# Start spacing of the per-group attention work that runs behind the second graph convolution

A Trainium2 kernel in Tile, reviewed for correctness before it was run.

## The reference

~~~python
import numpy as np
import jax
import jax.numpy as jnp
def _softmax(x, axis=-1):
    return jax.nn.softmax(x, axis=axis)
def _gelu(x):
    return jax.nn.gelu(x, approximate=True)
def _silu(x):
    return jax.nn.silu(x)
def _sigmoid(x):
    return jax.nn.sigmoid(x)
def _layernorm(x, axis=-1, eps=1e-05):
    m = jnp.mean(x, axis=axis, keepdims=True)
    v = jnp.var(x, axis=axis, keepdims=True)
    return (x - m) / jnp.sqrt(v + eps)
def _scatter_add(tgt, idx, src, axis=0):
    return tgt.at[idx].add(src)
def _segment_sum(src, seg, n):
    return jax.ops.segment_sum(src, seg, n)
kernel_name = 'mk_gnn_preln_d2_gnn_r8_c30648'
def setup_inputs(seed: int=0):
    np.random.seed(seed)
    _w = jnp.asarray
    def _rec_inputs():
        import jax
        import jax.numpy as jnp
        _gk = jax.random.key(seed)
        x = -0.0003713 + 1 * jax.random.normal(jax.random.fold_in(_gk, 1), (12500, 256), jnp.float32)
        src = jax.random.randint(jax.random.fold_in(_gk, 2), (200000,), 0, 12500, jnp.int32)
        dst = jax.random.randint(jax.random.fold_in(_gk, 3), (200000,), 0, 12500, jnp.int32)
        _o = jnp.argsort(dst, stable=True)
        src = src[_o]
        dst = dst[_o]
        return (x, src, dst)
    x, src, dst = _rec_inputs()
    def _L0_gnn_setup():
        import jax, jax.numpy as jnp
        import numpy as np
        N_NODES = 6250
        N_EDGES = 100000
        D_IN = 256
        D_H = 256
        def _gcn_conv(x, W, b, src, dst, n):
            h = x @ W
            ones = jnp.ones(src.shape[0], dtype=x.dtype)
            deg = jax.ops.segment_sum(ones, dst, num_segments=n)
            dinv = jnp.where(deg > 0, jax.lax.rsqrt(deg), 0.0)
            norm = dinv[src] * dinv[dst]
            msgs = h[src] * norm[:, None]
            out = jax.ops.segment_sum(msgs, dst, num_segments=n)
            return out + b
        key = jax.random.key(seed)
        ks = jax.random.split(key, 10)
        s = 1.0 / np.sqrt(D_H)
        x = jax.random.normal(ks[0], (N_NODES, D_IN), dtype=jnp.float32)
        edge_index = jax.random.randint(ks[1], (2, N_EDGES), 0, N_NODES, dtype=jnp.int64)
        return {'x': x, 'edge_index': edge_index, 'W_pre': jax.random.normal(ks[2], (D_IN, D_H), dtype=jnp.float32) * s, 'b_pre': jnp.zeros((D_H,), dtype=jnp.float32), 'W1': jax.random.normal(ks[3], (D_H, D_H), dtype=jnp.float32) * s, 'b1': jnp.zeros((D_H,), dtype=jnp.float32), 'W2': jax.random.normal(ks[4], (D_H, D_H), dtype=jnp.float32) * s, 'b2': jnp.zeros((D_H,), dtype=jnp.float32), 'W_post': jax.random.normal(ks[5], (D_H, D_H), dtype=jnp.float32) * s, 'b_post': jnp.zeros((D_H,), dtype=jnp.float32)}
    _L0_gnn_all = _L0_gnn_setup()
    _L0_gnn_in = {k: v for k, v in _L0_gnn_all.items() if k in ('W_pre', 'b_pre', 'W1', 'b1', 'W2', 'b2', 'W_post', 'b_post')}
    del _L0_gnn_all
    def _L1_gnn_setup():
        import jax, jax.numpy as jnp
        import numpy as np
        N, IN_CH, HEADS, OUT_CH, E = (6250, 256, 4, 64, 100000)
        key = jax.random.key(seed)
        k1, k2, k3, k4, k5 = jax.random.split(key, 5)
        x = jax.random.normal(k1, (N, IN_CH), dtype=jnp.float32)
        edge_index = jax.random.randint(k2, (2, E), 0, N, dtype=jnp.int64)
        bw = float(np.sqrt(6.0 / (IN_CH + HEADS * OUT_CH)))
        ba = float(np.sqrt(6.0 / (HEADS + OUT_CH)))
        weight = jax.random.uniform(k3, (IN_CH, HEADS * OUT_CH), jnp.float32, -bw, bw)
        attn_l = jax.random.uniform(k4, (HEADS, OUT_CH), jnp.float32, -ba, ba)
        attn_r = jax.random.uniform(k5, (HEADS, OUT_CH), jnp.float32, -ba, ba)
        return {'x': x, 'edge_index': edge_index, 'weight': weight, 'attn_l': attn_l, 'attn_r': attn_r}
    _L1_gnn_all = _L1_gnn_setup()
    _L1_gnn_in = {k: v for k, v in _L1_gnn_all.items() if k in ('weight', 'attn_l', 'attn_r')}
    del _L1_gnn_all
    return {'x': x, 'src': src, 'dst': dst, 'L0_gnn_W_pre': _L0_gnn_in['W_pre'], 'L0_gnn_b_pre': _L0_gnn_in['b_pre'], 'L0_gnn_W1': _L0_gnn_in['W1'], 'L0_gnn_b1': _L0_gnn_in['b1'], 'L0_gnn_W2': _L0_gnn_in['W2'], 'L0_gnn_b2': _L0_gnn_in['b2'], 'L0_gnn_W_post': _L0_gnn_in['W_post'], 'L0_gnn_b_post': _L0_gnn_in['b_post'], 'L1_gnn_weight': _L1_gnn_in['weight'], 'L1_gnn_attn_l': _L1_gnn_in['attn_l'], 'L1_gnn_attn_r': _L1_gnn_in['attn_r']}
def reference(x, src, dst, L0_gnn_W_pre, L0_gnn_b_pre, L0_gnn_W1, L0_gnn_b1, L0_gnn_W2, L0_gnn_b2, L0_gnn_W_post, L0_gnn_b_post, L1_gnn_weight, L1_gnn_attn_l, L1_gnn_attn_r):
    import jax
    import jax.numpy as jnp
    def _L0_gnn_ref(x, edge_index, W_pre, b_pre, W1, b1, W2, b2, W_post, b_post):
        import jax, jax.numpy as jnp
        import numpy as np
        N_NODES = 6250
        N_EDGES = 100000
        D_IN = 256
        D_H = 256
        def _gcn_conv(x, W, b, src, dst, n):
            h = x @ W
            ones = jnp.ones(src.shape[0], dtype=x.dtype)
            deg = jax.ops.segment_sum(ones, dst, num_segments=n)
            dinv = jnp.where(deg > 0, jax.lax.rsqrt(deg), 0.0)
            norm = dinv[src] * dinv[dst]
            msgs = h[src] * norm[:, None]
            out = jax.ops.segment_sum(msgs, dst, num_segments=n)
            return out + b
        n = x.shape[0]
        loops = jnp.arange(n, dtype=edge_index.dtype)
        src = jnp.concatenate([edge_index[0], loops])
        dst = jnp.concatenate([edge_index[1], loops])
        h = x @ W_pre + b_pre
        h = _gcn_conv(h, W1, b1, src, dst, n)
        h = jax.nn.relu(h)
        h = _gcn_conv(h, W2, b2, src, dst, n)
        h = jax.nn.relu(h)
        y = h @ W_post + b_post
        return y
    def _L1_gnn_ref(x, edge_index, weight, attn_l, attn_r):
        import jax, jax.numpy as jnp
        import numpy as np
        N, IN_CH, HEADS, OUT_CH, E = (6250, 256, 4, 64, 100000)
        heads, out_ch = attn_l.shape
        n = x.shape[0]
        xt = jnp.matmul(x, weight).reshape(-1, heads, out_ch)
        row, col = (edge_index[0], edge_index[1])
        alpha_l = jnp.einsum('ehd,hd->eh', xt[row], attn_l)
        alpha_r = jnp.einsum('ehd,hd->eh', xt[col], attn_r)
        alpha = jax.nn.softmax(jax.nn.leaky_relu(alpha_l + alpha_r, 0.01), axis=1)
        tmp = jnp.einsum('nh,nhd->nd', alpha[:n], xt[col[:n]])
        out = jnp.broadcast_to(tmp[:, None, :], (n, heads, out_ch))
        return out.reshape(n, heads * out_ch)
    edge_index = jnp.stack([src, dst])
    h = jnp.maximum(_layernorm(x, axis=-1), 0.0)
    x = x + _L0_gnn_ref(h, edge_index, L0_gnn_W_pre, L0_gnn_b_pre, L0_gnn_W1, L0_gnn_b1, L0_gnn_W2, L0_gnn_b2, L0_gnn_W_post, L0_gnn_b_post)
    h = jnp.maximum(_layernorm(x, axis=-1), 0.0)
    x = x + _L1_gnn_ref(h, edge_index, L1_gnn_weight, L1_gnn_attn_l, L1_gnn_attn_r)
    return x
_drawn_inputs = setup_inputs
def setup_inputs(seed=0):
    import zlib
    import numpy as np
    out = dict(_drawn_inputs(seed))
    spreads = {'L0_gnn_b_pre': (0.0, 0.1),
     'L0_gnn_b1': (0.0, 0.1),
     'L0_gnn_b2': (0.0, 0.1),
     'L0_gnn_b_post': (0.0, 0.1)}
    factors = {}
    for name, (base, spread) in spreads.items():
        noise = np.random.default_rng([zlib.crc32(name.encode()), seed]).standard_normal(out[name].shape)
        drawn = base * np.exp(spread * noise) if base else spread * noise
        out[name] = jnp.asarray(drawn.astype(out[name].dtype))
    for name, factor in factors.items():
        out[name] = (out[name] * factor).astype(out[name].dtype)
    return out
~~~

## The kernel before

This version deadlocked:

~~~text
DeadlockException: Deadlock detected!
Tile fxr_35156 (needed by I-35157, InstDMACopy from kernel.py::1757) is waiting for a slot of tag 'fxr' (without tag= or offset=, a tile's tag is its name) of pool 'fatt' (bufs=2); all of that tag's slots are held by fxr_35143, fxr_35146.
If the tiles on a line above must be live at the same time, raise bufs= for their tag or give some of them another tag.
  line 1970, in kernel: with tile.TileContext(nc) as tc:
~~~

Parts that the change does not touch are left out, as marked.

~~~python
from contextlib import ExitStack
import concourse.bass as bass
import concourse.tile as tile
from concourse import mybir
from concourse._compat import with_exitstack
from concourse.masks import make_identity
F32 = mybir.dt.float32
BF16 = mybir.dt.bfloat16
I32 = mybir.dt.int32
AF = mybir.ActivationFunctionType
ALU = mybir.AluOpType
AX = mybir.AxisListType
PSUM = bass.MemoryType.PSUM
DRAM = bass.MemoryType.DRAM
P = 128
EPS = 1e-5
SLOPE = 0.01
NOWHERE = 1 << 20
def general_path(
    ctx: ExitStack,
    tc: tile.TileContext,
    x: bass.AP,
# ... lines 23 to 36 left out
):
    nc = tc.nc
    N, D = x.shape
    (E,) = src.shape
    H, C = attn_l.shape
    KC = D // P
    WT = 2
    WN = WT * P
    NW = -(-N // WN)
    NT = NW * WT
    ET = -(-E // P)
    EG = -(-ET // P)
    U = -(-E // (NW * P)) + 2
    assert EG * P >= ET + U and N <= E and D == H * C
    DA = D + 2 * H
    const = ctx.enter_context(tc.tile_pool(name="const", bufs=1))
    work = ctx.enter_context(tc.tile_pool(name="work", bufs=2))
    psum = ctx.enter_context(tc.tile_pool(name="psum", bufs=2, space=PSUM))
    dram = ctx.enter_context(tc.tile_pool(name="dram", bufs=1, space=DRAM))
    table1 = dram.tile([NT * P, D], F32, name="table1")
    table2 = dram.tile([NT * P, D], F32, name="table2")
    table3 = dram.tile([NT * P, DA], F32, name="table3")
    ident = const.tile([P, P], F32, name="ident")
    make_identity(nc, ident)
    iota_n = const.tile([P, WN], F32, name="iota_n")
    nc.gpsimd.iota(iota_n, pattern=[[1, WN]], base=0, channel_multiplier=0,
                   allow_small_or_imprecise_dtypes=True)
    eps = const.tile([P, 1], F32, name="eps")
    nc.vector.memset(eps, EPS)
    src_t = const.tile([P, EG * P], I32, name="src_t")
    dst_t = const.tile([P, EG * P], F32, name="dst_t")
    dst_i = const.tile([P, NT], I32, name="dst_i")
    al_i = const.tile([P, NT], I32, name="al_i")
    dinv = const.tile([P, NT], F32, name="dinv")
    bounds = const.tile([1, 2, NW], I32, name="bounds")
    rows = const.tile([P, NT, D], F32, name="rows")
    def load_w(w, name):
        t = const.tile([P, KC, w.shape[1]], F32, name=name)
        nc.scalar.dma_start(t, w.rearrange("(k p) n -> p k n", p=P))
        return t
    def load_row(b, name):
        t = const.tile([P, b.shape[0]], F32, name=name)
        nc.scalar.dma_start(t, b.partition_broadcast(P))
        return t
    with tc.tile_pool(name="prep", bufs=1) as prep:
        full = E // (P * P)
        whole, rest = divmod(E - full * P * P, P)
        def load_edges(e, pad, name):
            t = prep.tile([P, EG, P], I32, name=name)
# ... lines 86 to 99 left out
        bp = const.tile([P, KC], F32, name="bp")
        nc.scalar.dma_start(bp, b_pre.rearrange("(k p) -> p k", p=P))
        wa = load_w(w1, "wa")
        dst_f = prep.tile([P, EG, P], F32, name="dst_f")
        nc.vector.tensor_copy(dst_f, dst_r)
        src_f = prep.tile([P, EG, P], F32, name="src_f")
        nc.scalar.activation(src_f, src_r, AF.Copy)
        for g0 in range(0, EG, 4):
            g1 = min(g0 + 4, EG)
            for f, t in ((dst_f, dst_t), (src_f, src_t)):
                pt = psum.tile([P, 4, P], F32, name="pt")
# ... lines 111 to 117 left out
        t_min = prep.tile([P, EG], F32, name="t_min")
        nc.vector.tensor_reduce(t_min, dst_f, AX.X, ALU.min)
        real = prep.tile([P, EG, P], F32, name="real")
        nc.vector.scalar_tensor_tensor(real, dst_f, float(NOWHERE), dst_f,
                                       op0=ALU.is_lt, op1=ALU.mult)
        t_max = prep.tile([P, EG], F32, name="t_max")
        nc.vector.tensor_reduce(t_max, real, AX.X, ALU.max)
        lo = prep.tile([P, EG, NW], F32, name="lo")
        nc.gpsimd.iota(lo, pattern=[[0, EG], [WN, NW]], base=0, channel_multiplier=0,
                       allow_small_or_imprecise_dtypes=True)
        number = prep.tile([P, EG, NW], F32, name="number")
        nc.gpsimd.iota(number, pattern=[[P, EG], [0, NW]], base=0, channel_multiplier=1,
                       allow_small_or_imprecise_dtypes=True)
        may = prep.tile([P, EG, NW], F32, name="may")
        nc.vector.tensor_tensor(may, t_max[:, :, None].to_broadcast([P, EG, NW]), lo, ALU.is_ge)
        nc.vector.tensor_scalar(lo, lo, float(WN - 1), None, op0=ALU.add)
        below = prep.tile([P, EG, NW], F32, name="below")
        nc.vector.tensor_tensor(below, t_min[:, :, None].to_broadcast([P, EG, NW]), lo, ALU.is_le)
        nc.vector.tensor_mul(may, may, below)
        ends = prep.tile([P, EG, NW], F32, name="ends")
# ... lines 138 to 140 left out
        both = prep.tile([P, 2, NW], F32, name="both")
        nc.vector.tensor_reduce(both[:, 0, :], number.rearrange("p g w -> p w g"), AX.X, ALU.min)
        nc.vector.tensor_reduce(both[:, 1, :], ends.rearrange("p g w -> p w g"), AX.X, ALU.max)
        col = prep.tile([NW, 2], F32, name="col")
        for i, op in ((0, ALU.min), (1, ALU.max)):
            pb = psum.tile([NW, P], F32, name="pt")
# ... lines 147 to 150 left out
        for i in range(2):
            pc = psum.tile([1, NW], F32, name="pm")
            nc.tensor.transpose(pc, col[:, i:i + 1], ident[:NW, :NW])
            nc.vector.tensor_copy(bounds[:, i, :], pc)
    with tc.tile_pool(name="deg", bufs=1) as deg:
        whole_i = deg.tile([P, EG * P], I32, name="whole_i")
        nc.vector.tensor_copy(whole_i, dst_t)
        part_i = deg.tile([P, EG * P], I32, name="part_i")
        place = deg.tile([P, EG * P], BF16, name="place")
        tile_of = deg.tile([P, EG * P], BF16, name="tile_of")
# ... lines 161 to 165 left out
        iota_b = deg.tile([P, P], BF16, name="iota_b")
        nc.vector.tensor_copy(iota_b, iota_n[:, :P])
        count = psum.tile([P, NT], F32, name="po")
        B = 16
        for t0 in range(0, ET, B):
            n = min(B, ET - t0)
            hot_p = deg.tile([P, B, P], BF16, name="hot_p", bufs=2)
            hot_t = deg.tile([P, B, NT], BF16, name="hot_t", bufs=2)
# ... lines 174 to 180 left out
        root = deg.tile([P, NT], F32, name="root")
        nc.scalar.activation(root, count, AF.Sqrt, bias=1.0)
        nc.vector.reciprocal(dinv, root)
    def load_x(w, name):
        t = work.tile([P, WT, D], F32, name=name, bufs=3)
# ... lines 186 to 195 left out
    def normed(v):
        stats = work.tile([P, WT, 6], F32, name="stats")
        mv = work.tile([P, WT, 2], F32, name="mv")
# ... lines 199 to 201 left out
        dev = work.tile([P, WT], F32, name="dev")
        nc.scalar.activation(dev, mv[:, :, 1], AF.Sqrt, bias=eps)
        nc.vector.reciprocal(dev, dev)
        h = work.tile([P, WT, D], F32, name="h")
# ... lines 206 to 209 left out
    def relu_turned(h):
        pt = psum.tile([P, KC, WT, P], F32, name="pt")
# ... lines 212 to 214 left out
        ht = work.tile([P, KC, WN], F32, name="ht")
# ... lines 216 to 221 left out
    def to_table(ht, w_sb, w, table):
        for c in range(WT):
            po = psum.tile([P, D], F32, name="po")
# ... lines 225 to 229 left out
    def add_edges(table):
        with tc.tile_pool(name="edges", bufs=2) as ep:
            for w in range(NW):
# ... lines 233 to 237 left out
                with tc.For_i(first, end, U) as t:
                    to = ep.tile([P, U], F32, name="to")
                    nc.vector.tensor_scalar(to, dst_t[:, bass.ds(t, U)], float(-w * WN), None,
                                            op0=ALU.add)
                    frm = ep.tile([P, U], I32, name="frm")
                    nc.vector.tensor_copy(frm, src_t[:, bass.ds(t, U)])
                    acc = [psum.tile([P, D], F32, name=f"acc{c}", bufs=1) for c in range(WT)]
                    for j in range(U):
                        got = ep.tile([P, D], F32, name="got", bufs=16)
# ... lines 247 to 249 left out
                        hot = ep.tile([P, WN], F32, name="hot", bufs=4)
# ... lines 251 to 258 left out
    def received(w, bias):
        h = work.tile([P, WT, D], F32, name="h")
# ... lines 261 to 265 left out
    for w in range(NW):
        ht = relu_turned(normed(load_x(w, "xt")))
        pm = psum.tile([P, KC, WN], F32, name="pm")
# ... lines 269 to 272 left out
        h1 = work.tile([P, KC, WN], F32, name="h1")
# ... lines 274 to 281 left out
    wg = const.tile([P, KC, DA], F32, name="wg")
    nc.scalar.dma_start(wg[:, :, :D], w_gat.rearrange("(k p) n -> p k n", p=P))
    for i, a in enumerate((attn_l, attn_r)):
        ar = load_row(a.rearrange("h c -> (h c)"), f"attn{i}")
        for k in range(KC):
            prod = work.tile([P, H, C], F32, name="prod")
# ... lines 288 to 293 left out
    for w in range(NW):
# ... lines 295 to 298 left out
        for c in range(WT):
            po = psum.tile([P, D], F32, name="po")
# ... lines 301 to 303 left out
        got = work.tile([P, WT, DA], F32, name="xa")
        for c in range(WT):
            pm = psum.tile([P, DA], F32, name="pm")
# ... lines 307 to 309 left out
    G = 7
    left = table3[:].rearrange("n (a h) -> (n a) h", h=H)
    with tc.tile_pool(name="att", bufs=2) as ap:
        for t0 in range(0, NT, G):
            g = min(G, NT - t0)
            xa = ap.tile([P, G, DA], F32, name="xg", bufs=3)
            al = ap.tile([P, G, H], F32, name="al", bufs=3)
# ... lines 317 to 323 left out
            s = ap.tile([P, G, H], F32, name="s")
# ... lines 325 to 327 left out
            m = ap.tile([P, G], F32, name="m")
# ... lines 329 to 336 left out
            res = ap.tile([P, G, D], F32, name="res", bufs=3)
            for j in range(g):
                part = ap.tile([P, H, C], F32, name="part")
                nc.vector.tensor_mul(part, xa[:, j, :D].rearrange("p (h c) -> p h c", h=H),
                                     s[:, j, :, None].to_broadcast([P, H, C]))
                mix = ap.tile([P, C], F32, name="mix")
# ... lines 343 to 372 left out
):
    nc = tc.nc
    N, D = x.shape
    (E,) = src.shape
    H, C = attn_l.shape
    KC = D // P
    J = 14
    CE = J * P
    NCH = -(-E // CE)
    NT = -(-N // P)
    assert D == H * C
    M = 112
    LAG = 96
    OFF = 2 * LAG + P
    BW = OFF + P
    STEPS = 3
    LW_BUF = BW + STEPS * P
    D1 = D + 4
    DA = D + 2 * H
    DR = D + H
    G = 7
    NG = NT // G
# ... lines 395 to 398 left out
    const = ctx.enter_context(tc.tile_pool(name="fconst", bufs=1))
    dram = ctx.enter_context(tc.tile_pool(name="fdram", bufs=1, space=DRAM))
    table1 = dram.tile([NT * P, D1], F32, name="ftable1")
    table2 = dram.tile([NT * P, D], F32, name="ftable2")
    parts1 = dram.tile([NT * P, 3 * D1], BF16, name="parts1")
    parts2 = dram.tile([NT * P, 3 * D], BF16, name="parts2")
    kept_x = dram.tile([NT * P, D], F32, name="kept_x")
    AC = -(-N // CE)
    XW = (M * (AC - 1) + OFF + P - 1) // P + 1
    assert AC * J == NT and AC * CE <= E and XW < NT
    CH = C + 1
    assert H * CH == DR
    table_r = dram.tile([XW * P, DR], F32, name="table_r")
    STAGES = [(0, 18), (18, 36), (36, 54), (54, 72), (72, 84)]
    LATE = STAGES[-1][1]
    NLW = NT - LATE
    KL = 16
    NB = P // H
    HE = G * P
    LIMITS = [LATE if k < 10 else LATE + G if k == 10 else NT for k in range(KL)]
    assert KL % 8 == 0 and 8 * NLW * H <= 512 and KL * 6 <= 512
    lo_rows = dram.tile([NT, P], BF16, name="lo_rows")
    rel_rows = dram.tile([NT, P], BF16, name="rel_rows")
    listed = dram.tile([P, KL, 6], F32, name="listed")
    starts = dram.tile([1, NT + KL], I32, name="starts")
    late_hot = dram.tile([P, KL * P], F32, name="late_hot")
    late_end = dram.tile([KL * P, DR], F32, name="late_end")
    roots = dram.tile([NT, P], F32, name="roots")
    ident = const.tile([P, P], F32, name="fident")
    make_identity(nc, ident)
    iota_w = const.tile([P, P], F32, name="iota_w")
    nc.gpsimd.iota(iota_w, pattern=[[1, P]], base=0, channel_multiplier=0,
                   allow_small_or_imprecise_dtypes=True)
    eps = const.tile([P, 1], F32, name="feps")
    nc.vector.memset(eps, EPS)
    warm = const.tile([P, 1], F32, name="warm")
    nc.scalar.activation(warm, eps, AF.Sqrt)
    src_t = const.tile([P, NCH, J], I32, name="fsrc_t")
    to_t = const.tile([P, NCH, J], F32, name="to_t")
    offs = const.tile([1, NCH], I32, name="offs")
    dinv = const.tile([P, NT], F32, name="fdinv")
    dinv2 = const.tile([P, NT], F32, name="fdinv2")
    root_t = const.tile([NT, P], F32, name="root_t")
    kept_n = const.tile([1, 1], F32, name="kept_n")
    TW = 2
    src_0 = const.tile([P, J], I32, name="src_0")
    to_0 = const.tile([P, J], F32, name="to_0")
    from_0 = const.tile([P, TW, J], F32, name="from_0")
    keeps = const.tile([NCH, 2], F32, name="keeps")
    counted = const.tile([1, 1], F32, name="fcounted")
    lane = const.tile([P, 1], F32, name="lane")
    nc.gpsimd.iota(lane, pattern=[[0, 1]], base=0, channel_multiplier=1,
                   allow_small_or_imprecise_dtypes=True)
    wf = const.tile([P, KC, D], F32, name="wf")
    bb = const.tile([2, D], F32, name="bb")
    RAW = 4
    KR = RAW * J
    assert KR <= P and KR * P <= E
    lohi = dram.tile([2, KR, P], BF16, name="lohi")
    ring = ctx.enter_context(ExitStack())
    gp = ring.enter_context(tc.tile_pool(name="fgots", bufs=1))
    d_src = gp.tile([P, KR], F32, name="d_src")
    raw_mv = gp.tile([P, KR, 2], F32, name="raw_mv")
    raw_sc = gp.tile([P, KR], F32, name="raw_sc")
    raw_st = gp.tile([P, J, 6], F32, name="raw_st")
    parts_d = gp.tile([P, 3, NT], BF16, name="parts_d")
    one = gp.tile([NT, 1], F32, name="fone")
    nc.vector.memset(one, 1.0)
    def new_got():
        return gp.tile([P, J, D1], F32, name="fgot", bufs=RAW + 1)
# ... lines 469 to 511 left out
    with tc.tile_pool(name="fprep", bufs=1) as prep:
        LB = 16
        R = 2 * LB
        NL = 2 * LAG + P
        L = 7
        c_of = [0, 28, 56, 84, 105, NCH]
        NPT = len(c_of) - 1
        CP = [c_of[k + 1] - c_of[k] for k in range(NPT)]
        Q = [n // L for n in CP]
        I = J * max(Q)
        BLOCK = 4 * max(CP)
        JB = [min(BLOCK // n, J) for n in CP]
        NA = NT * P // LB
        AW = [(n * M + NL) // LB + 2 for n in CP]
        AW = [n + n % 2 for n in AW]
# ... lines 527 to 531 left out
        rows_p = edges.enter_context(tc.tile_pool(name="frows", bufs=1))
        def load_edges(e, pad, name):
            t = rows_p.tile([NCH, CE], I32, name=name)
# ... lines 535 to 542 left out
        early_t = rows_p.tile([KR, 5 * P], F32, name="early")
# ... lines 544 to 546 left out
        wp = prep.tile([P, KC, D], F32, name="fwp")
        nc.scalar.dma_start(wp, w_pre.rearrange("(k p) n -> p k n", p=P))
        wa = prep.tile([P, KC, D], F32, name="fwa")
        nc.scalar.dma_start(wa, w1.rearrange("(k p) n -> p k n", p=P))
        bp = prep.tile([P, KC], F32, name="fbp")
# ... lines 552 to 556 left out
        raw_i = prep.tile([P, KR], I32, name="raw_i")
        with tc.tile_pool(name="epsum", bufs=1, space=PSUM) as psum:
            pe = psum.tile([P, KR], F32, name="fe")
# ... lines 560 to 576 left out
        XB, XM = 4, 3
        XR = XB + XM + 2
        assert NG < 2 * XR - 2
        def load_x():
# ... lines 581 to 586 left out
            else:
                pool = prep if low else more
                xt = pool.tile([P, G, D1], F32, name="fxt", bufs=XB if low else XM)
# ... lines 590 to 601 left out
        def new_hot_n():
            return prep.tile([I, L * max(AW)], BF16, name="hot_n", bufs=2)
        zeros = new_hot_n()[:1, :512]
        nc.gpsimd.memset(zeros, 0.0)
        slide = prep.tile([P, 2 * I - 1], BF16, name="slide")
        nc.gpsimd.memset(slide, 0.0)
        nc.gpsimd.memset(slide[:, I - 1:I], 1.0)
        iota_r = prep.tile([P, R, BLOCK], BF16, name="iota_r")
        nc.gpsimd.iota(iota_r, pattern=[[1, R], [0, BLOCK]], base=0, channel_multiplier=0,
                       allow_small_or_imprecise_dtypes=True)
        perm = prep.tile([NCH, NPT, max(Q), L], F32, name="perm")
# ... lines 613 to 618 left out
        mean = prep.tile([NCH, 1], F32, name="fmean")
# ... lines 620 to 622 left out
        mean_i = prep.tile([NCH, 1], I32, name="mean_i")
        nc.gpsimd.tensor_copy(mean_i, mean)
        fetch(4)
        sel = prep.tile([2 * R, P // LB, P], F32, name="sel")
        BQ = P // LB
        cols = prep.tile([P, R * BLOCK], BF16, name="hot_r", bufs=2).bitcast(F32)
# ... lines 629 to 632 left out
        with tc.tile_pool(name="spsum", bufs=2, space=PSUM) as psum:
            for q0 in range(0, BQ, 4):
                ps = psum.tile([2 * R, 4, P], F32, name="fsel")
# ... lines 636 to 638 left out
        low_i = prep.tile([NCH, J], I32, name="low_i")
        nc.vector.tensor_scalar(low_i, dst_r.rearrange("c (j e) -> c j e", e=P)[:, :, 0],
                                ~(LB - 1), None, op0=ALU.bitwise_and)
        low = prep.tile([NCH, J], F32, name="low")
        nc.vector.tensor_copy(low, low_i)
        near = rows_p.tile([NCH, CE], F32, name="near_f")
# ... lines 645 to 647 left out
        by_kq = prep.tile([NCH, NPT, max(Q)], F32, name="by_kq")
        nc.vector.tensor_reduce(by_kq, perm, AX.X, ALU.add)
        by_kl = prep.tile([NCH, NPT, L], F32, name="by_kl")
        nc.vector.tensor_reduce(by_kl, perm.rearrange("c k q l -> c k l q"), AX.X, ALU.add)
        low_q = [prep.tile([NCH, J, q], F32, name=f"low_q{k}") for k, q in enumerate(Q)]
# ... lines 653 to 655 left out
        iota_a = prep.tile([I, L, max(AW)], BF16, name="iota_a")
        nc.gpsimd.iota(iota_a, pattern=[[0, L], [1, max(AW)]], base=0, channel_multiplier=0,
                       allow_small_or_imprecise_dtypes=True)
        base = prep.tile([NCH, 1], F32, name="base")
# ... lines 660 to 662 left out
        near_t = prep.tile([P, J, NCH], BF16, name="near_t")
        deg = prep.tile([P, NT], F32, name="fdeg")
        root = prep.tile([P, NT], F32, name="froot")
        mv = prep.tile([P, NT, 2], F32, name="fmv")
        sc = prep.tile([P, NT], F32, name="fsc")
        nb = prep.tile([P, NT], F32, name="fnb")
        def offsets():
            off = prep.tile([NCH, 1], F32, name="off")
# ... lines 671 to 673 left out
            ok = prep.tile([NCH, 2], F32, name="ok")
# ... lines 675 to 684 left out
        with tc.tile_pool(name="wpsum", bufs=2, space=PSUM) as psum:
            wpt = prep.tile([P, KC, D], F32, name="wpt")
            for k in range(KC):
                pt = psum.tile([P, D], F32, name="fw")
# ... lines 689 to 692 left out
            for i in range(KC):
                pw = psum.tile([P, D], F32, name="fw")
# ... lines 695 to 698 left out
            pw = psum.tile([P, D], F32, name="fw")
# ... lines 700 to 703 left out
        with tc.tile_pool(name="fpsum", bufs=2, space=PSUM) as psum, \
                tc.tile_pool(name="cpsum", bufs=1, space=PSUM) as cpsum:
            AB = -(-NA // 512)
            count = [cpsum.tile([R, 512], F32, name=f"count{i}") for i in range(AB)]
# ... lines 708 to 710 left out
            def turned(rows, t, copy):
                for j0 in range(0, J, 4):
                    n = min(4, J - j0)
                    pt = psum.tile([P, 4, NCH], F32, name="ft")
# ... lines 715 to 721 left out
            a_bf = prep.tile([I, NPT, L], BF16, name="a_bf")
            pa = psum.tile([I, NPT, L], F32, name="ft")
# ... lines 724 to 741 left out
            def stats(g):
                w0 = g * G
                st = prep.tile([P, G, 6], F32, name="fstats", bufs=2)
# ... lines 745 to 752 left out
            def count_block(k, j0):
                m = min(JB[k], J - j0)
                n, q_n, rows = CP[k], Q[k], J * Q[k]
                hot = prep.tile([P, R * BLOCK], BF16, name="hot_r", bufs=2)
# ... lines 757 to 761 left out
                if j0 == 0:
                    parts[k] = cpsum.tile([I, R, L], F32, name="tiles", bufs=2)[:rows]
# ... lines 764 to 769 left out
            def place(k):
                rows, aw = J * Q[k], AW[k]
                tiles = prep.tile([I, R, L], BF16, name="tiles_b", bufs=2)[:rows]
# ... lines 773 to 786 left out
                cs = prep.tile([2 * R, nw * BQ], F32, name=f"counted{k}")
# ... lines 788 to 796 left out
                parts[k] = psum.tile([P, NT], F32, name="fdegs", bufs=1)
# ... lines 798 to 857 left out
            for s, (k, j0) in enumerate(blocks):
# ... lines 859 to 866 left out
                if late is not None:
                    place(late)
                    late = None
                    due.append((s + 2, k - 1 if k and j0 == 0 else k))
                if j0 + JB[k] >= J:
                    late = k
# ... lines 873 to 877 left out
                if s == 2:
                    turn_src()
                    edges.close()
                    more = edges.enter_context(tc.tile_pool(name="fmore", bufs=1))
# ... lines 882 to 885 left out
            raw_stats(0)
            due.append((len(blocks), late))
            while n_stats < NG or due:
                if to_scale and to_scale[0] + 1 < n_stats:
# ... lines 890 to 895 left out
            rest = prep.tile([P, NT], F32, name="fdeg2")
# ... lines 897 to 901 left out
            ends = raw_ends(0, prep.tile([P, R * BLOCK], BF16, name="hot_r", bufs=2))
            some = prep.tile([P, 1], F32, name="degs")
# ... lines 904 to 907 left out
            fk = psum.tile([P, 4, P], F32, name="fk", bufs=1)
# ... lines 909 to 913 left out
            after = [raw_block(ends, m, psum.tile([P, 4 * P], F32, name="ft"), j0)
# ... lines 915 to 919 left out
            after = [raw_block(ends, m, psum.tile([P, 4 * P], F32, name="ft"), j0)
# ... lines 921 to 923 left out
            copied = raw_sum(0, m, psum.tile([P, 4 * P], F32, name="ft"))
# ... lines 925 to 930 left out
    wb = const.tile([P, KC, D], F32, name="fwb")
    wo = const.tile([P, KC, D], F32, name="fwo")
    b2c = const.tile([P, KC], F32, name="fb2c")
    bob = const.tile([P, D], F32, name="fbob")
    wg = const.tile([P, KC, DA], F32, name="fwg")
    def check_chunks(work, psum):
        last = E - (NCH - 1) * CE
        far = work.tile([P, 2, NCH], F32, name="far2", bufs=1)
# ... lines 939 to 944 left out
        pt = psum.tile([P, KC + 2, P], F32, name="fpt", bufs=1)
        for i in range(2):
            nc.tensor.transpose(pt[:NCH, i, :], far[:, i, :], ident)
        ends = work.tile([NCH, 2], F32, name="far_ends", bufs=1)
# ... lines 949 to 966 left out
    def load_late(pool):
# ... lines 968 to 976 left out
        for a in (attn_r, attn_l):
            ar = pool.tile([P, D], F32, name="far", bufs=2)
            nc.scalar.dma_start(ar, a.rearrange("h c -> (h c)").partition_broadcast(P))
            attn.append(ar)
        return attn
    def late_weights(pool, attn):
        for i, ar in enumerate(attn):
            for k in range(KC):
                prod = pool.tile([P, H, C], F32, name="fprod", bufs=1)
# ... lines 986 to 990 left out
    def convolve(ep, table, stride, width, ahead, with_sum, psum, prepare, finish, lacking=False,
# ... lines 992 to 996 left out
        def at(t, step, fills=None, then=None):
            d = {"t": t, "n": state["n"], "step": step, "fills": fills, "then": then}
            state["n"] += 1
            due.append(d)
            return d
        def do(d):
# ... lines 1003 to 1023 left out
        def new_buf():
            buf = work.tile([P, KC, LW_BUF], F32, name="buf", bufs=2)
            sbuf = work.tile([1, LW_BUF], F32, name="sbuf", bufs=2) if with_sum else None
            return buf, sbuf
        def load_rows(n0, n):
            s = work.tile([P, stride], F32, name="self", bufs=4)
# ... lines 1030 to 1038 left out
        def new_turned(v):
            v["pt"] = psum.tile([P, 2 * KC, P], F32, name="fturn", bufs=1)
            if with_sum:
                v["ps"] = psum.tile([1, 2, P], F32, name="fsum", bufs=1)
# ... lines 1043 to 1055 left out
        const_p = psum.tile([P, 512], F32, name="iota_p", bufs=1)
# ... lines 1057 to 1066 left out
        def new_hot(c):
            if since == 0:
                return ep.tile([P, J, P], BF16, name="fhot", bufs=3)
            h = ep.tile([P, J, P], F32, name="fhot", bufs=3)
# ... lines 1071 to 1079 left out
        def new_rows_of():
            if with_sum:
                return new_got()
            return rows_p.tile([P, J, 3 * stride], BF16, name="fgot", bufs=ahead)
        def late_sums():
# ... lines 1085 to 1090 left out
            px = psum.tile([P, 512], F32, name="fY", bufs=1)[:, :KC * P]
# ... lines 1092 to 1096 left out
            many = work.tile([P, KC, P], F32, name="fz", bufs=2)
            nc.scalar.activation(many, px, AF.Copy)
            return many, [load_rows((NT - TW + i) * P, P) for i in range(TW)]
        def close(c, acc, t):
            sb = work.tile([P, width], F32, name="fsums", bufs=3)
# ... lines 1102 to 1162 left out
        for c in range(1, len(raw)):
            raw_lohi[c] = raw_ends(c, rows_p.tile([P, 2 * CE], BF16, name="lohi_t",
                                                  bufs=len(raw) - 1))
        def fpt():
            return psum.tile([P, 4, P], F32, name="fpt", bufs=1).rearrange("p a b -> p (a b)")
        def raw_ahead(c, j):
            if j == 1:
                raw_hots(raw_lohi[c])
                raw_m[c] = rows_p.tile([P, CE], F32, name="fsources", bufs=1)
# ... lines 1172 to 1179 left out
        for t, (c, j) in enumerate(tiles):
            if j == 0:
                acc = psum.tile([P, width], F32, name="facc", bufs=2 if not with_sum else 3)
# ... lines 1183 to 1224 left out
    def in_psum(psum, w, name, shape, other, other_shape, bufs=1):
        if w + 1 < NT:
            return psum.tile(shape, F32, name=name, bufs=1)
        return psum.tile(other_shape, F32, name=other, bufs=bufs)
    def fills(w, name):
        return name if w + 1 < NT else name + "_last"
    def prepare1(work, w):
        fs = work.tile([2, P], F32, name="fins", bufs=4)
        nc.sync.dma_start(fs[1:2, :], root_t[w:w + 1, :])
        return fs
    def finish1(work, psum, w, buf, sbuf, fs):
# ... lines 1236 to 1242 left out
        def e():
            po = v["po"]
            nc.scalar.activation(po, po, AF.Relu, scale=dinv2[:, w:w + 1])
            v["parts"] = work.tile([P, 3, D], BF16, name="fparts", bufs=2)
            nc.scalar.activation(v["parts"][:, 0, :], po, AF.Copy)
            o = work.tile([P, D], F32, name="fo", bufs=2)
# ... lines 1249 to 1263 left out
    def split_rows(pool, psum):
        rows = {}
        def load(w):
            t = pool.tile([P, G * P], BF16, name="list_h", bufs=2)
            rows[w] = t.bitcast(F32)[:, :D1]
            nc.sync.dma_start(rows[w], table1[w * P:(w + 1) * P, :])
        def step(t):
# ... lines 1271 to 1273 left out
            if k >= 2:
                p = psum.tile([P, KC + 2, P], F32, name="fpt", bufs=1)
                p = p.rearrange("p a b -> p (a b)")[:, :D1]
                b = pool.tile([P, 3, D1], BF16, name="frow_p", bufs=2)
# ... lines 1278 to 1285 left out
    FIRST, EACH = (RAW + 1) * J, 3
    SINCE = (FIRST + EACH * (NT + 2)) // J + 2
    ONE = 9
    assert 3 * D1 * ONE <= 2 * D1 * J
    def list_late(pool, psum, ps):
        v = {}
        def bank():
            return psum.tile([P, KC + 2, P], F32, name="fpt", bufs=1).rearrange("p a b -> p (a b)")
        def begin():
            v["src"] = pool.tile([NT, P], I32, name="src_98", bufs=1)
            nc.sync.dma_start(v["src"], src[:NT * P].rearrange("(t p) -> t p", p=P))
            v["dst"] = pool.tile([NT, P], I32, name="dst_98", bufs=1)
            nc.sync.dma_start(v["dst"], dst[:NT * P].rearrange("(t p) -> t p", p=P))
            v["ones"] = pool.tile([P, P], F32, name="ones", bufs=1)
            nc.vector.memset(v["ones"], 1.0)
            v["upper"] = pool.tile([P, P], F32, name="upper", bufs=1)
            nc.vector.tensor_scalar(v["upper"], ps["iota"], lane, None, op0=ALU.is_gt)
        def split_src():
            lo = pool.tile([NT, P], I32, name="lo_98", bufs=1)
            nc.vector.tensor_scalar(lo, v["src"], P - 1, None, op0=ALU.bitwise_and)
            lo_b = pool.tile([NT, P], BF16, name="lo_98b", bufs=1)
            nc.vector.tensor_copy(lo_b, lo)
            nc.sync.dma_start(lo_rows, lo_b)
        def split_dst():
            d = v["d"] = pool.tile([NT, P], F32, name="d_98", bufs=1)
            nc.scalar.activation(d, v["dst"], AF.Copy)
            base = v["base"] = pool.tile([NT, 1], F32, name="base_98", bufs=1)
            nc.vector.tensor_scalar(base, d[:, 0:1], float(XW * P - NB), None, op0=ALU.min)
            rel = pool.tile([NT, P], F32, name="rel_98", bufs=1)
            nc.vector.tensor_scalar(rel, d, base, None, op0=ALU.subtract)
            rel_b = pool.tile([NT, P], BF16, name="rel_98b", bufs=1)
            nc.vector.tensor_copy(rel_b, rel)
            nc.sync.dma_start(rel_rows, rel_b)
            ok = v["ok"] = pool.tile([NT, 2], F32, name="ok_98", bufs=1)
# ... lines 1320 to 1330 left out
        def turned():
            v["d_i"] = pool.tile([P, NT], I32, name="d_i", bufs=1)
            nc.vector.tensor_copy(v["d_i"], v["pt"][:, :NT])
            v["at"] = pool.tile([1, NT + KL], I32, name="at_i", bufs=1)
# ... lines 1335 to 1337 left out
        def fields():
            f = v["f"] = pool.tile([P, NT, 6], BF16, name="fields", bufs=1)
            part = pool.tile([P, NT], I32, name="part_i", bufs=1)
# ... lines 1341 to 1348 left out
        def which():
            late = v["late"] = pool.tile([P, NT], F32, name="is_late", bufs=1)
            nc.vector.tensor_scalar(late, v["f"][:, :, 3], float(LATE), None, op0=ALU.is_ge)
            nc.vector.scalar_tensor_tensor(late[:, NT - 1:], lane, float(N - (NT - 1) * P),
                                           late[:, NT - 1:], op0=ALU.is_lt, op1=ALU.mult)
            v["many"] = pool.tile([P, 1], F32, name="many_l", bufs=1)
# ... lines 1355 to 1359 left out
        def counts():
            v["of_tile"] = pool.tile([NT, P], F32, name="of_tile", bufs=1)
            nc.vector.tensor_copy(v["of_tile"], v["pt"][:NT, 0:1].to_broadcast([NT, P]))
            v["all"] = pool.tile([P, 2], F32, name="all_l", bufs=1)
            nc.vector.tensor_copy(v["all"][:, 0:1], v["pt"][:, 1:2])
            nc.vector.tensor_scalar(v["all"][:, 1:2], v["pt"][:, 1:2], -1.0, None, op0=ALU.add)
            ok = pool.tile([1, 2], F32, name="ok_all", bufs=1)
# ... lines 1367 to 1376 left out
        def places():
            pos = v["pos"] = pool.tile([P, NT], F32, name="pos", bufs=1)
# ... lines 1379 to 1381 left out
            part = pool.tile([P, NT], I32, name="part_i", bufs=1)
            whole = pool.tile([P, NT], I32, name="whole_i", bufs=1)
            nc.vector.tensor_copy(whole, pos)
            v["a"] = pool.tile([P, NT], F32, name="pos_a", bufs=1)
            v["b"] = pool.tile([P, NT], F32, name="pos_b", bufs=1)
# ... lines 1387 to 1391 left out
        def last_one():
            last = pool.tile([P, NT], F32, name="is_last", bufs=1)
            nc.vector.scalar_tensor_tensor(last, v["pos"], v["all"][:, 1:2], v["late"],
                                           op0=ALU.is_equal, op1=ALU.mult)
            some = pool.tile([P, 6, NT], F32, name="of_last", bufs=1)
            nc.vector.tensor_tensor(some, v["f"].rearrange("p t f -> p f t"),
                                    last[:, None, :].to_broadcast([P, 6, NT]), ALU.mult)
            v["of_last"] = pool.tile([P, 6], F32, name="last_f", bufs=1)
            nc.vector.tensor_reduce(v["of_last"], some, AX.X, ALU.add)
        def hots(b):
            t = slice(b * G, (b + 1) * G)
            hot = pool.tile([P, G * P], BF16, name="list_h", bufs=2)
# ... lines 1404 to 1409 left out
            v["val", b] = val = pool.tile([P, G, KL, 6], BF16, name="list_v", bufs=2)
# ... lines 1411 to 1419 left out
        def take():
            v["l"] = pool.tile([P, KL, 6], F32, name="list_l", bufs=1)
# ... lines 1422 to 1426 left out
        def fill():
            pad = pool.tile([P, KL], F32, name="pad", bufs=1)
# ... lines 1429 to 1431 left out
            more = pool.tile([P, KL, 6], F32, name="list_m", bufs=1)
# ... lines 1433 to 1438 left out
            v["ends"] = pool.tile([P, KL], F32, name="ends_l", bufs=1)
# ... lines 1440 to 1444 left out
        def spanned():
            first = pool.tile([P, KL], F32, name="first_l", bufs=1)
# ... lines 1447 to 1450 left out
            ok = pool.tile([P, 4], F32, name="ok_l", bufs=1)
# ... lines 1452 to 1455 left out
            room = pool.tile([P, KL], F32, name="room", bufs=1)
# ... lines 1457 to 1486 left out
    with tc.tile_pool(name="psum1", bufs=1, space=PSUM) as psum, \
            tc.tile_pool(name="edges1", bufs=1) as ep, \
            tc.tile_pool(name="fwork1", bufs=2) as work, \
            tc.tile_pool(name="flate1", bufs=1) as late:
# ... lines 1491 to 1496 left out
    rows_p = ctx.enter_context(tc.tile_pool(name="fgots2", bufs=1))
    ap = ctx.enter_context(tc.tile_pool(name="fatt", bufs=1))
    l_all = ap.tile([P, NT, H], F32, name="l_all")
    al = ap.tile([P, NT, H], F32, name="al_all")
    ends = ap.tile([P, NT, CH], F32, name="ends_all")
    late_l = ap.tile([P, KL, 6], F32, name="late_l")
    late_i = ap.tile([P, 2, KL], I32, name="late_i")
    at_i = ap.tile([1, NT + KL], I32, name="starts_i")
    hi_t = ap.tile([P, NT], F32, name="hi_t")
    node = ap.tile([P, 1], F32, name="node_q")
    head = ap.tile([P, H], F32, name="head_q")
    QP = P // 4
    assert G * H <= QP
    pick = ap.tile([3 * QP, G, P], BF16, name="pick")
    ident_b = ap.tile([P, P], BF16, name="ident_b")
    l_parts = {}
    mixes = ap.tile([P, 2 * G, C], F32, name="mixes")
# ... lines 1514 to 1519 left out
    def prepare2(work, w):
        n = min(P, N - w * P)
        rb = work.tile([P, P], F32, name="rb", bufs=3)
        nc.sync.dma_start(rb, roots[w:w + 1, :].rearrange("a p -> (a p)").partition_broadcast(P))
        xb = work.tile([P, D], F32, name="fxb", bufs=3)
# ... lines 1525 to 1531 left out
    def finish2(work, psum, w, buf, pre, bias):
        v = {"root": pre[0], "x": pre[1]}
        def in_bank(name, other, shape, n, bufs):
            if w + 1 < NT:
                return psum.tile([P, 512], F32, name=name, bufs=1)[:, :n]
            t = psum.tile(shape, F32, name=other, bufs=bufs)
# ... lines 1538 to 1547 left out
        def e():
            y = work.tile([P, KC, P], F32, name="fy", bufs=1)
# ... lines 1550 to 1552 left out
            v["z"] = work.tile([P, KC, P], F32, name="fz", bufs=2)
# ... lines 1554 to 1560 left out
        def g():
            x2 = v["x2"] = work.tile([P, D], F32, name="fx2", bufs=3)
# ... lines 1563 to 1565 left out
            st = work.tile([P, 6], F32, name="st2")
            nc.vector.bn_stats(st, x2)
            mv = v["mv"] = work.tile([P, 2], F32, name="mv2")
            nc.vector.bn_aggr(mv, st)
            v["sc"] = work.tile([P, 1], F32, name="sc2")
            nc.scalar.activation(v["sc"], mv[:, 1:2], AF.Sqrt, bias=eps)
            mark("x", w)
        def h():
            nc.vector.reciprocal(v["sc"], v["sc"])
            v["nb"] = work.tile([P, 1], F32, name="nb2")
            nc.vector.scalar_tensor_tensor(v["nb"], v["mv"][:, 0:1], -1.0, v["sc"],
                                           op0=ALU.mult, op1=ALU.mult)
            v["h"] = work.tile([P, D], F32, name="h2")
# ... lines 1579 to 1583 left out
        def k():
            v["ht"] = work.tile([P, KC, P], F32, name="ht2")
# ... lines 1586 to 1592 left out
        def r():
            if w < XW:
                xa = work.tile([P, DR], F32, name="fxa", bufs=1)
# ... lines 1596 to 1627 left out
    def attend(psum):
        by_head = table_r[:].rearrange("n (h c) -> (n h) c", h=H)
        items = []
        def when(key, n):
            return lambda: done2[key] >= n
        def bank():
            return psum.tile([P, 512], F32, name="behind", bufs=2)
        def new_hot():
            return ap.tile([P, HE], F32, name="hot_s", bufs=2)
        def row_of(rows, b, name, bufs):
            r = ap.tile([P, HE], BF16, name=name, bufs=bufs)
# ... lines 1639 to 1692 left out
        def alpha_r(b):
# ... lines 1694 to 1697 left out
            def equal():
                v["h"] = hot_of(v["row"], "node")
                v["r"] = ap.tile([P, G, H], F32, name="right", bufs=2)
# ... lines 1701 to 1710 left out
        def l_of_stage(s):
            w0, w1 = STAGES[s]
            n = (w1 - w0) * H
            def f():
                b = l_parts[s] = ap.tile([P, 3, 18 * H], BF16, name="l_parts", bufs=1)[:, :, :n]
                left = ap.tile([P, 18 * H], F32, name="l_left", bufs=1)[:, :n]
# ... lines 1717 to 1719 left out
        def alpha_l(s, b):
# ... lines 1721 to 1737 left out
            def taken():
                mask = ap.tile([P, G, 18], F32, name="mask", bufs=1)[:, :, :nw]
# ... lines 1740 to 1744 left out
                some = ap.tile([P, G, H], F32, name="some_l", bufs=1)
# ... lines 1746 to 1754 left out
        def load_kept(t0, n):
            kept = ap.tile([P, G, D], F32, name="fxr", bufs=2)
# ... lines 1757 to 1759 left out
        def group(b):
            v = {}
            t = slice(b * G, (b + 1) * G)
            whole = (b + 1) * G <= LATE
            load_lo, _, equal, product, taken = alpha_l(len(STAGES) - 1, b)
            def load():
# ... lines 1766 to 1769 left out
                v["m"] = ap.tile([P, G], F32, name="m_all", bufs=2)
                v["w"] = ap.tile([P, HE], F32, name="weights", bufs=1)
                v["soft"] = softmax(al[:, t, :], v["m"])
            def split():
                v["s"] = ap.tile([P, 3, QP], BF16, name="share_p", bufs=1)
                nc.vector.memset(v["s"], 0.0)
                left = ap.tile([P, G * H], F32, name="share_l", bufs=1)
# ... lines 1777 to 1782 left out
            def turned():
                v["a"] = ap.tile([3 * QP, P], BF16, name="turned_a", bufs=2)
# ... lines 1785 to 1804 left out
            def end():
                if whole:
                    add_mix(b * G, G, v["kept"], v["p"])
                else:
                    o = b * G - LATE
                    nc.scalar.activation(mixes[:, o:o + G, :], v["p"], AF.Copy)
            return [load, None, equal, product, taken, lambda: v["soft"][0](),
                    lambda: v["soft"][1](), split, turn, turned, over(0, 4), weigh(0, 4), over(4, G),
                    weigh(4, G), mix, end]
        def rest(t0, n):
# ... lines 1815 to 1817 left out
            def end():
                add_mix(t0, n, v["kept"], mixes[:, t0 - LATE:t0 - LATE + n, :])
            return [load, None, None, end]
        def begin():
            nc.sync.dma_start(late_l, listed)
            nc.sync.dma_start(at_i, starts)
            part = ap.tile([P, NT], I32, name="part_2")
# ... lines 1825 to 1827 left out
            q_i = ap.tile([P, 2], I32, name="q_i")
# ... lines 1829 to 1833 left out
            of_head = ap.tile([P, 1], F32, name="of_head")
# ... lines 1835 to 1837 left out
        def picked():
# ... lines 1839 to 1841 left out
            for i in range(3):
                k = slice(i * QP, i * QP + G * H)
                for j in range(G):
                    nc.scalar.activation(pick[k, j, :].rearrange("k (n h) -> k n h", h=H),
                                         ident[k, None, i * QP + j * H:i * QP + (j + 1) * H]
                                         .to_broadcast([G * H, NB, H]), AF.Copy)
        items.append((when("w", 1), 4, [begin, None, picked, None]))
        for t in range(0, NT, G):
            items.append((when("w", XW), G, [lambda t=t + i: ends_of_tile(t) for i in range(G)]))
        for b in range(NG):
            items.append((when("w", XW), 4, alpha_r(b)))
        for b in range(KL // 4):
            items.append((when("w", XW), 6, late_hots(b)))
        for k in range(KL):
            items.append((when("w", XW), 4, late_ends(k)))
        for s in range(len(STAGES) - 1):
            items.append((when("w", STAGES[s][1]), 2, l_of_stage(s)))
            for b in range(NG):
                items.append((when("w", STAGES[s][1]), 4, alpha_l(s, b)))
        items.append((when("w", LATE), 2, l_of_stage(len(STAGES) - 1)))
        for b in range(NG):
            items.append((when("w", LATE), 12, group(b)))
        for t0, n in ((LATE, G), (LATE + G, 4), (LATE + G + 4, 3)):
            items.append((when("x", t0 + n), 1, rest(t0, n)))
        return items
    def give2(iota_p, rest):
        give(iota_p, rest)
        banks["lane"], banks["node"] = rest[:, 0:1], rest[:, 1:2]
        nc.vector.tensor_copy(banks["lane"], lane)
    assert NT - LATE == 2 * G
    def tail_begins():
        def room(n):
            t = rows_p.tile([P, J, 3 * D], BF16, name="fgot", bufs=3)
# ... lines 1875 to 1880 left out
        late_loads()
        nc.vector.tensor_tensor(sets["mask"], iota_w[:, None, LATE:NT].to_broadcast([P, KL, NLW]),
                                late_l[:, :, 3:4].to_broadcast([P, KL, NLW]), ALU.is_equal)
        assert done2["x"] >= LATE + G
        fetch_x(LATE + G)
    def late_loads():
        if "hot" in sets and sets.pop("last", False):
# ... lines 1888 to 1897 left out
    work = ctx.enter_context(tc.tile_pool(name="fwork2", bufs=2))
    ep = ctx.enter_context(tc.tile_pool(name="edges2", bufs=1))
    with tc.tile_pool(name="psum2", bufs=1, space=PSUM) as psum:
# ... lines 1901 to 1905 left out
    with tc.tile_pool(name="apsum", bufs=1, space=PSUM) as psum:
        heads = sets["end"].rearrange("p k (h c) -> p k h c", h=H)
        s = ap.tile([P, KL, H], F32, name="tail_s")
        z = [psum.tile([P, 8, NLW, H], F32, name="tail_z", bufs=KL // 8) for b in range(KL // 8)]
        for k in range(KL):
            nc.tensor.matmul(z[k // 8][:, k % 8, :, :], sets["hot"][:, k * P:(k + 1) * P],
                             l_all[:, LATE:, :], start=True, stop=True)
        for b, p in enumerate(z):
            k = slice(b * 8, (b + 1) * 8)
# ... lines 1915 to 1918 left out
        share = psum.tile([P, KL, H], F32, name="tail_share")
        for f in softmax(s, ap.tile([P, KL], F32, name="tail_m"), share):
            f()
        k0 = 0
        for n in [2, 2] + [4] * ((KL - 4) // 4):
            k = slice(k0, k0 + n)
            near = psum.tile([P, 2, 512], F32, name="tail_near", bufs=2)
# ... lines 1926 to 1929 left out
            mix = psum.tile([P, 4, C], F32, name="tail_mix")[:, :n, :]
# ... lines 1931 to 1940 left out
def kernel_body(tc, *args):
    nc = tc.nc
    with tc.tile_pool(name="flag", bufs=1) as flag:
        bad = flag.tile([1, 1], I32, name="bad")
# ... lines 1945 to 1952 left out
_INS = ['x', 'src', 'dst', 'L0_gnn_W_pre', 'L0_gnn_b_pre', 'L0_gnn_W1', 'L0_gnn_b1', 'L0_gnn_W2',
        'L0_gnn_b2', 'L0_gnn_W_post', 'L0_gnn_b_post', 'L1_gnn_weight', 'L1_gnn_attn_l',
        'L1_gnn_attn_r']
_OUTS = [((12500, 256), 'float32')]
def kernel(**inputs):
# ... lines 1958 to 1962 left out
    for name in _INS:
        a = _np.ascontiguousarray(inputs[name])
        arrays[f"in_{name}_dram"] = a
        args.append(nc.dram_tensor(f"in_{name}_dram", a.shape, mybir.dt.from_np(a.dtype), kind="ExternalInput").ap())
    for i, (shape, dtype) in enumerate(_OUTS):
        dt = mybir.dt.from_np(_np.dtype(dtype))
        args.append(nc.dram_tensor(f"out_{i}_dram", shape, dt, kind="ExternalOutput").ap())
# ... lines 1970 to 1974 left out
~~~

## The change

The attention layer is cut into short steps that are issued between the edge tiles of the second convolution. Each entry of `items` gives a readiness condition, the number of turns before the next entry may start, and the list of steps. The change starts the fourteen `group(b)` entries ten turns apart instead of twelve. The last group and the three `rest` entries then begin earlier, while the convolution is still producing its last tiles, and the two `fxr` buffers serve the three `rest` entries.

~~~diff
--- before.py
+++ after.py
@@ -1859,9 +1859,9 @@
             for b in range(NG):
                 items.append((when("w", STAGES[s][1]), 4, alpha_l(s, b)))
         items.append((when("w", LATE), 2, l_of_stage(len(STAGES) - 1)))
         for b in range(NG):
-            items.append((when("w", LATE), 12, group(b)))
+            items.append((when("w", LATE), 10, group(b)))
         for t0, n in ((LATE, G), (LATE + G, 4), (LATE + G + 4, 3)):
             items.append((when("x", t0 + n), 1, rest(t0, n)))
         return items
     def give2(iota_p, rest):
~~~

## The check

The check is the build for the chip, then a run in the instruction-level simulator with its race detector on. The run must end, and the outputs must be finite and agree with the reference within bounds. The ways it can end:

A. it passes
B. a data race: two accesses to the same memory (SBUF, PSUM or DRAM) that nothing orders, a PSUM bank conflict among them
C. a semaphore race: a wait that different increments can meet, or an increment or clear that is not ordered with a wait and can change what the wait sees
D. deadlock or hang: instructions wait on each other for ever, whether the build finds the cycle, the simulator stops, or the run times out
E. NaN or inf turns up in an output or on the way
F. wrong values: finite, but they differ from the reference by more than the check allows
G. a read of memory that was never written or still holds another tile's data, or an access out of bounds
H. the build refuses the kernel: no space, an operand or instruction that the hardware rules do not allow, or a check of the builder such as low-precision accumulation
I. the chip stops the program with an error

## The review, before the run

**What deadlocked before.** `load_kept` allocates `fxr` with `bufs=2`. The three `rest` entries have spacing 1 and steps `[load, None, None, end]`. If all three are ready together, the third load is issued two turns after the first, and the first `end` only at three.

The ids in the message fit this exactly:
- 35143/35144 are the first rest load.
- 35145 is the last group's `weigh(4, G)`.
- 35146/35147 are the second load.
- 35148 to 35155 are `mix`, one bank and seven matmuls.
- 35156/35157 are the third load.

No convolution instruction lies between them. The old schedule therefore reached `rest` after the convolution had drained, with x >= 98 already true.

**Effect of 10.** From w >= LATE, `l_of_stage` takes 2 turns. The fourteen groups then take 140 turns instead of 168, so the first rest may start at turn 142 instead of 170. The rests stay apart only if `when("x", 95)` and `when("x", 98)` still hold the later two back. `bufs` and the spacing of 1 are unchanged, so this is a timing cure.

**Is 28 turns enough?** A tile completes when 112(c+1) - 96 >= 128(w+1).
- Tile 83 completes after chunk 96, about edge tile 1358.
- Tile 90 completes near 1470.
- Tile 94 completes near 1540.
- The last tiles complete after the final chunk, near 1563.

With one turn per edge tile and similar finishing lag, x >= 91 comes about 110 turns after w >= 84, and x >= 95 about 175 turns after. x >= 98 comes only at the drain. On that reckoning the first rest runs alone at 142 to 145. The other two start later and fit two slots.

The old message needs the drain to begin by about turn 171. That fits a finishing lag of some 35 edge tiles, which the `STEPS * P` slack in the buffer allows. If turns are issued only on some edge tiles, the drain could come before 144 and the same deadlock would return. The driver is not shown.

**Second hazard.** The last group's `end` (step 15) writes `mixes[:, 7:14]`. The second rest may now start at step 11 of that group, and its `end` would read `mixes[:, 7:11]` at step 14, one turn before the write. With 12 that read came at step 16. Only the x >= 95 condition guards it, and by the count above that arrives well after turn 143. The first rest reads `mixes[:, 0:7]` at the last group's step 13. Group 12 wrote them at that group's step 5, so this is safe.

**Closer overlap of groups.**
- `fxr`: a whole group holds it over steps 0 to 15. Group b+2 starts at 20, so at most two are live. Groups 12 and 13 add to `mixes` and appear not to load it.
- `behind`, two banks: the old group's second `over` is live 12–13, the next group's `product` 13–14, and `mix` 14–15. Older steps are issued first, so two suffice.
- `weights`, bufs=1: written from step 11, read by `mix` at 14, next write at 21.
- `share_p` and `share_l` (bufs=1) are used around steps 7 to 8. `turned_a` (bufs=2) is used over 9 to 12. `mask` and `some_l` stay within step 4. All are clear of the next group.
- The last stage's `l_parts` is allocated once, before the groups, and only read afterwards.

**Unchanged.** Shapes, dtypes, matmul flags and arithmetic are the same. Tile generates the semaphores and tracks the tiles.

**Least trust.** The three `rest` entries with spacing 1 over two `fxr` slots, held apart only by the progress of x.

Chances: A 58%, B 3%, C 1%, D 24%, E 2%, F 3%, G 7%, H 1%, I 1%.

Forecast: A

## The result

The version read memory that it had not written, or went out of bounds.

~~~text
RuntimeError: Attempt to read data for sbuf tensor mixes_15832 (id: 1244) accessed memory that's potentially conflicting with
  - buf_14667 (line 1025, 
~~~

## The repair

A later version passed the same check. Against the failing version:

~~~diff
--- before.py
+++ after.py
@@ -1854,19 +1854,19 @@
             items.append((when("w", XW), 6, late_hots(b)))
         for k in range(KL):
             items.append((when("w", XW), 4, late_ends(k)))
         for s in range(len(STAGES) - 1):
             items.append((when("w", STAGES[s][1]), 2, l_of_stage(s)))
             for b in range(NG):
                 items.append((when("w", STAGES[s][1]), 4, alpha_l(s, b)))
         items.append((when("w", LATE), 2, l_of_stage(len(STAGES) - 1)))
         for b in range(NG):
-            items.append((when("w", LATE), 10, group(b)))
+            items.append((when("w", LATE), 17 if b + 1 == NG else 10, group(b)))
         for t0, n in ((LATE, G), (LATE + G, 4), (LATE + G + 4, 3)):
             items.append((when("x", t0 + n), 1, rest(t0, n)))
         return items
     def give2(iota_p, rest):
         give(iota_p, rest)
         banks["lane"], banks["node"] = rest[:, 0:1], rest[:, 1:2]
         nc.vector.tensor_copy(banks["lane"], lane)
     assert NT - LATE == 2 * G
     def tail_begins():
~~~

## Why

**The lines.** `items.append((when("w", LATE), 10, group(b)))` lets the next entry begin ten turns after a group begins. A group's list has sixteen steps, `load` at 0 to `end` at 15. For the last two groups, `end` is the only shown writer of `mixes`: `nc.scalar.activation(mixes[:, o:o + G, :], v["p"], AF.Copy)`. The `rest` entries read it: `add_mix(t0, n, v["kept"], mixes[:, t0 - LATE:t0 - LATE + n, :])`, at step 3 of `[load, None, None, end]`.

**The halves.** `LATE` is 84 and `G` is 7. Group 12 writes columns 0:7 and group 13 writes 7:14. The three rests read 0:7, 7:11 and 11:14.

**The arithmetic.** Let group 13 begin at turn S, with one step per turn and older entries first. The ids in the earlier deadlock message fit that order; the driver is left out.
- Group 12 began at S-10 and writes 0:7 at S+5. The first rest begins at S+10 or later and reads at S+13 or later. That is safe.
- Group 13 writes 7:14 at S+15. The second rest can begin at S+11 and reads 7:11 at S+14, one turn before the write.
- The third rest can read at S+15 at the earliest, behind the write under older-first order.

With 12 the second rest would read at S+16 at the earliest, after the write. That was a margin of one turn, stated nowhere in the code shown.

**From order to message.** Tile takes dependencies from the order in which the code issues accesses. A read issued before the write gets no wait on it; the later write waits for the read instead. So the simulated read meets bytes that `mixes` has never written. The message, before it is cut off, says they potentially conflict with `buf_14667`, line 1025, the `buf` of `new_buf`. Its number is lower than that of `mixes_15832`, which is created before the second convolution, so it is a tile of the first one.

The error comes from a read of data in the simulator, so the build got through. Hence the `fxr` deadlock did not recur. The third load must have come after the first rest's `end`, which means `when("x", 98)` was still false when `when("x", 95)` was already true.

**The repair.** `17 if b + 1 == NG else 10` makes the first rest begin at S+17 at the earliest, two turns after the last write. All three reads are then issued after both writes, whatever `done2["x"]` says, and Tile orders them. This cures the read and does not merely silence the check. The 10 kept for the other thirteen groups does not enter the count that puts the read before the write.

The repair does not touch the slot limit behind the old deadlock. `fxr` still has `bufs=2` and the rests still have spacing 1, so if all three conditions held at once, three loads would again come before the first `end`. That stays clear by timing: the rests can start at turn 2 + 130 + 17 = 149 after the last stage begins, against 170 in the version that deadlocked.

**Not settled.** The message is cut off and names no reading instruction. That it is the second rest follows from the count. The driver, the body of `add_mix` and the place where `w` is marked are left out.

## On a chip

Yes, by the code (not run): nothing makes the read wait for the write, so the second `rest` would hand `add_mix` leftover bytes of earlier tiles (the message names a first-convolution `buf`) for node tiles 91 to 94, and those output rows would be wrong. Nothing shown says the chip would report it.

## The review in hindsight

The review found the place and the exact turns: the second rest's "`end` would read `mixes[:, 7:11]` at step 14, one turn before the write". It then chose A.

The step that went wrong is "Only the x >= 95 condition guards it, and by the count above that arrives well after turn 143." That took one turn per edge tile and the same finishing lag for `x` as for `w`, with neither checked. The code does mark `x` on its own, with `mark("x", w)` in step `g`, while step `r` of the same tile is still to come.

The review's own numbers also disagreed. It put x >= 95 about 175 turns after w >= 84. The old deadlock, on the same turn count, had the third rest loading at turn 172, with x >= 98 already true. The review moved only the drain to explain this and kept the later arrival for x >= 95.

No timing was needed to see the gap. `when("x", t0 + n)` speaks of the kept rows and never of `mixes`. Apart from the timing of `x`, the spacing was what protected `mixes`: 12 + 1 + 3 = 16 lies after step 15, while 10 + 1 + 3 = 14 does not. The 24% on D rested on the same doubt about timing; the slot deadlock did not recur.

## What to carry to other kernels

When a hand-written software pipeline has its start spacing shortened, list for each shared buffer the step that writes it and the step that reads it, and check that the sum of the spacings from the writer's entry to the reader's entry, plus the reader's step, still falls after the writer's step. A readiness condition on another quantity does not order that pair. Tile orders a read only behind writes issued before it, so a reader moved ahead of its writer can build and then read bytes that the writer has not yet written. A cure for one deadlock by timing can spend a margin that some other buffer relied on.
